# A change to a kernel

A Trainium2 kernel in raw Bass. Each change is traced through the code before it is run; then its result is given, and at the end why.

## The inputs

The reference program's inputs, by name, type and shape:

~~~text
x: float32 [64, 64, 128]
ctx_2048: float32 [64, 64, 256]
mask_BxS2_fk1: float32 [64, 64]
mask_BxS2_if0: int32 [64, 64]
mask_BxS2_ik0: int32 [64, 64]
g_xattn: float32 [4]
g_ffn: float32 [4]
L0_xattn_W_src: float32 [256, 256]
L0_xattn_b_src: float32 [256]
L0_xattn_W_tgt: float32 [128, 128]
L0_xattn_b_tgt: float32 [128]
L0_xattn_W_out: float32 [128, 256]
L0_xattn_b_out: float32 [128]
L0_ffn_wqkv: float32 [2, 128, 1536]
L0_ffn_q_scale: float32 [2, 64]
L0_ffn_k_scale: float32 [2, 64]
L0_ffn_wo: float32 [2, 512, 128]
L0_ffn_ln_g: float32 [2, 128]
L0_ffn_ln_b: float32 [2, 128]
L0_ffn_w1: float32 [2, 128, 682]
L0_ffn_b1: float32 [2, 682]
L0_ffn_w2: float32 [2, 341, 128]
L0_ffn_b2: float32 [2, 128]
L1_xattn_W_in: float32 [128, 128]
L1_xattn_b_in: float32 [128]
L1_xattn_g_res: float32 [128]
L1_xattn_g_init: float32 [256]
L1_ffn_Wg: float32 [128, 8]
L1_ffn_A: float32 [8, 128, 16]
L1_ffn_B: float32 [8, 16, 128]
L2_xattn_b: float32 [1]
L2_ffn_W1: float32 [512, 128]
L2_ffn_b1: float32 [512]
L2_ffn_W2: float32 [128, 512]
L2_ffn_b2: float32 [128]
L3_xattn_w_qkv: float32 [384, 128]
L3_xattn_w_proj: float32 [128, 128]
L3_xattn_b_proj: float32 [128]
L3_ffn_w1: float32 [512, 128]
L3_ffn_conv_w: float32 [512, 1, 3]
L3_ffn_conv_b: float32 [512]
L3_ffn_w2: float32 [128, 512]
~~~

## The kernel

This version passes the check below. Parts that the changes do not touch are left out, as marked.

~~~python
from contextlib import ExitStack
import math
import concourse.bass as bass
from concourse import mybir
ALU = mybir.AluOpType
ACT = mybir.ActivationFunctionType
AX = mybir.AxisListType
F32 = mybir.dt.float32
BF16 = mybir.dt.bfloat16
I32 = mybir.dt.int32
P = 128
D = 128
ROW = 64
B = 64
G = 8
EARLY = 4
VALUES = 3
TILES = B * ROW // P
CTX = 256
HID = 512
INNER = 512
FF, FFC = 341, 3
E, R = 8, 16
LN_EPS = 1e-5
# ... lines 25 to 29 left out
BANK = 512
# ... lines 31 to 35 left out
STAGES = {
# ... lines 37 to 53 left out
    "dve": """
# ... lines 55 to 63 left out
        """.split(),
    "pool": """
        l0a_rstd l0a_part l0f_rstd l0f0n_rstd l0f0_rot l0f0_one l0f0_rstd l0f1n_rstd l0f1_rot l0f1_one
        l0f1_rstd l1a_rstd l1f_rstd l2a_rstd l2f_rstd l2f_xb l3a_rstd l3f_rstd
        """.split(),
    "pick": """
        pick_reach picks
        """.split(),
# ... lines 72 to 77 stand in the diff
        """.split(),
}
PREPARED = {name: at + 1 for at, name in enumerate(STAGES["prep"])}
# ... lines 81 to 83 left out
TILE = "0123456789abcdefghijklmnopqrstuv"
SIDE = "ABCDEFGHIJKLMNOPQRSTUVWXYZ!#$%&*"
# ... lines 86 to 91 stand in the diff
        1111111111111111111111111122222222222222222222222222222222222222222222222222222222222222233333333333
        3333333333333333333333333333333333333333333333333333444444444444444444444444444444444444444444444444
# ... lines 94 to 169 left out
    "pool": """
# ... lines 171 to 175 left out
        ZZpppppppppppppppppp!!qqqqqqqqqqqqqqqqqq##rrrrrrrrrrrrrrrrrr$$ssssssssssssssssss%%tttttttttttttttttt
# ... lines 177 to 185 stand in the diff
l0a_kv 00000000000000000000000000000000 1 l0a_k
# ... lines 187 to 250 left out
for line in BANK_TABLE.strip().splitlines():
    name, of_tile, n, *readers = line.split()
    BANKS[name] = ([int(bank) for bank in of_tile], int(n), readers)
def turns(engine):
# ... lines 255 to 261 stand in the diff
            yield side, SIDE.index(symbol)
def positions(engine):
    stage, at = {}, {}
    for turn, (lane, i) in enumerate(turns(engine)):
# ... lines 266 to 268 left out
    return at
# ... lines 270 to 276 stand in the diff
        next(stages[of], None)
def flamingo_stack(nc, d, out):
    ctx = ExitStack()
    with ctx:
        def sb(name, shape, dt=F32):
            return ctx.enter_context(nc.sbuf_tensor(name, shape, dt))
        semaphores = {}
        def signal(name, s=None):
            name = name if s is None else f"{DONE[PLACES[name][0]]}_{s}"
            if name not in semaphores:
                semaphores[name] = ctx.enter_context(nc.semaphore(name))
            return semaphores[name]
# ... lines 289 to 291 left out
        def bc(ap, axis, n):
            shape = list(ap.shape)
            return ap.unsqueeze(axis).to_broadcast(shape[:axis] + [n] + shape[axis:])
        ident = sb("ident", [P, P])
        ident_bf = sb("ident_bf", [P, P], BF16)
        ones = sb("ones", [P, P])
# ... lines 298 to 304 left out
        part8 = sb("part8", [P, 4])
# ... lines 306 to 312 left out
        rows = sb("rows", [P, TILES * ROW], BF16)
        row_sel = sb("row_sel", [P, 3, P], BF16)
        bias_f = sb("bias_f", [P, BIASES // P])
        mask_f = sb("mask_f", [P, ROW // 2])
# ... lines 317 to 319 left out
        w_src = sb("w_src", [P, 2, 2 * D])
        w_tgt = sb("w_tgt", [P, D])
        w_out = sb("w_out", [P, 2, D])
        b_q = sb("b_q", [P, 1])
        b_k = sb("b_k", [P, 1])
# ... lines 325 to 331 left out
        turn = sb("turn", [P, 2, 2, 2, ROW])
# ... lines 333 to 340 stand in the diff
        tern_sum = sb("tern_sum", [P, 4])
        tern_step = sb("tern_step", [P, 4])
        tern_inv = sb("tern_inv", [P, 4])
        b_t1 = sb("b_t1", [P, HID])
        w_qkv3 = sb("w_qkv3", [P, 3 * D])
        w_proj3 = sb("w_proj3", [P, D])
        gate_in = sb("gate_in", [P, 8])
        gate = sb("gate", [P, 8])
        b_down = sb("b_down", [P, D])
        mask_col = sb("mask_col", [P, TILES])
        bound = sb("bound", [P, 32])
        xin = sb("xin", [P, EARLY, D])
        x = sb("x", [P, G, D])
        ctx_s = sb("ctx_s", [P, EARLY, CTX])
        ctx_t = sb("ctx_t", [P, EARLY, 2, P])
        mask_row = sb("mask_row", [P, EARLY, P])
        v_pair = sb("v_pair", [P, G, 2, 8, 17])
        v_pad = sb("v_pad", [P, VALUES, 2, 16, 32])
        plug = sb("plug", [P, EARLY, ROW])
# ... lines 360 to 368 left out
        ht = sb("ht", [P, G, P])
        ht_shift = sb("ht_shift", [P, G, 2, ROW])
        xt = sb("xt", [P, G, 2, ROW + 2])
# ... lines 372 to 386 left out
        k_part, quant_t = wide_a, wide_b[:, :, BANK:BANK + HID // 2].bitcast(BF16)
# ... lines 388 to 391 left out
        ps_all = ctx.enter_context(nc.psum_tensor("ps_all", [P, 8, BANK], F32))
        plug_dram = nc.dram_tensor("plug_dram", [B, ROW], F32, kind="Internal").ap()
# ... lines 394 to 396 left out
        raw = wide_a[:, G - 2:G, :].rearrange("p g (n h) -> p (g n) h", n=2)
# ... lines 398 to 404 left out
        def bank_of(name, i):
            return BANKS[name][0][i]
        def banks_of(i):
            def ps(name, a=0, n=None):
                bank, banks = bank_of(name, i), BANKS[name][1]
                whole = ps_all[:, bank:bank + banks, :].rearrange("p b w -> p (b w)")
                return whole[:, a:a + (n or banks * BANK)]
            def pair_of_banks(name, n):
                return ps_all[:, bank_of(name, i):bank_of(name, i) + 2, 0:n]
            return ps, pair_of_banks
        def bias_rows(name, n=D, at=0):
            a = BIAS_AT[name] + at
            return rows[:, a:a + n]
        mask_sel, ones3 = (row_sel[:, 0, :], row_sel[:, 1, :]), row_sel[:, 2, :]
# ... lines 419 to 426 stand in the diff
            (b_1, d["b_1"]), (ln_g, d["ln_g"]), (ln_b, d["ln_b"]), (w_2, d["w_2"]),
        ]
        later = [
            (w_in, d["w_in"]), (g_res, d["g_res"]), (g_init, d["g_init"]), (b_down, d["b_down"]), (w_b, d["w_b"]),
            (conv_rep, d["conv_w"]), (b_t1, d["b_t1"]), (w_qkv3, d["w_qkv3"]), (w_proj3, d["w_proj3"]),
        ]
        NOW, SOON, LATER = 16 * len(now), 16 * len(soon), 16 * len(later)
        def settle(eng, count):
# ... lines 435 to 440 stand in the diff
        def _(sp):
            def load_first(i):
                e = i % EARLY
                what = {
                    "xin": (xin[:, e, :], d["x"][i]),
                    "ctx_t": (ctx_t[:, e, :, :], d["ctx_t"][i]),
                    "mask_row": (mask_row[:, e, :], d["mask_f"][i].partition_broadcast(P)),
                    "ctx_s": (ctx_s[:, e, :], d["ctx"][i]),
                }
                for name in FIRST_IN:
                    to, of = what[name]
                    sp.dma_start(to, of).then_inc(signal(f"first_in{e}"), 16)
            def load_plug(i):
                e = i % EARLY
# ... lines 455 to 487 stand in the diff
                    sp.wait_ge(signal(name, s), reached(name, i))
                def other_half(n, values):
                    yield f"{n}_dup"
                    tile(f"{n}_vs")
                    sp.dma_start(values[64:128, 1, 1::2], values[0:64, 0, 1::2]).then_inc(signal(f"{n}_dup{s}"), 16)
                    sp.dma_start(values[0:64, 1, 0::2], values[64:128, 0, 0::2]).then_inc(signal(f"{n}_dup{s}"), 16)
                yield from other_half("l0a", v_pair[:, s, :, :, 0:16])
# ... lines 495 to 499 left out
                sp.dma_start(k_part[:, s, 0:BANK], d["k2"][i]).then_inc(signal(f"second_in{s}"), 16)
                sp.dma_start(v_pair[:, s].rearrange("p b h e -> p (b h e)"), d["v2"][i]).then_inc(
                    signal(f"second_in{s}"), 16)
                yield "first"
                if i + EARLY < TILES:
# ... lines 505 to 507 left out
                    load_first(i + EARLY)
# ... lines 509 to 524 stand in the diff
        def _(pool):
# ... lines 526 to 531 stand in the diff
            for half in range(2):
                gp.drain()
                gp.iota(position[64 * half:64 * half + 64, :], pattern=[[1, 32]], base=32 * half, channel_multiplier=0,
                       allow_small_or_imprecise_dtypes=True)
            gp.drain()
# ... lines 537 to 542 left out
            gp.drain().then_inc(signal("search_made"), 1)
# ... lines 544 to 547 left out
            gp.memset(ln_eps[:], LN_EPS)
            gp.memset(minus_half[:], -0.5)
            gp.memset(minus_round[:], -ROUND)
# ... lines 551 to 557 stand in the diff
                            pattern=[[1, P]], channel_multiplier=-1)
            for b in range(2):
                half = causal[64 * b:64 * b + 64, :]
                gp.drain()
                gp.affine_select(out=half, in_=half, compare_op=ALU.is_ge, fill=NEG, base=0,
                                pattern=[[-1, ROW]], channel_multiplier=1)
            gp.drain()
# ... lines 565 to 570 left out
            gp.drain()
# ... lines 572 to 577 left out
            gp.drain()
# ... lines 579 to 582 left out
            for b in range(2):
                gp.drain()
                gp.iota(patch_row[64 * b:64 * b + 64, :], pattern=[[0, 1]], base=0, channel_multiplier=1,
                       allow_small_or_imprecise_dtypes=True)
            gp.drain()
# ... lines 588 to 593 left out
            gp.drain().then_inc(signal("consts"), 1)
            tt(part16[:], head8[:, 0:4], head8[:, 4:8], ALU.add)
            tt(part8[:], head16[:, 0:4], head16[:, 4:8], ALU.add)
            gp.drain()
            tt(part8[:], part8[:], head16[:, 8:12], ALU.add)
            gp.drain()
            tt(part8[:], part8[:], head16[:, 12:16], ALU.add)
            with_bias = wide_b[:, 0, 0:P // 2].bitcast(BF16)
            gp.memset(with_bias, 1.0)
            gp.drain()
            gp.affine_select(out=with_bias, in_=with_bias, compare_op=ALU.is_ge, fill=0.0, base=-7, pattern=[[0, P]],
                             channel_multiplier=1)
            gp.drain()
            gp.affine_select(out=with_bias, in_=with_bias, compare_op=ALU.is_ge, fill=0.0, base=9, pattern=[[0, P]],
# ... lines 608 to 625 stand in the diff
                def tile(name):
                    pool.wait_ge(signal(name, s), reached(name, i))
# ... lines 628 to 634 stand in the diff
                tt(ctx_rms[:, e:e + 1], ctx_rms[:, e:e + 1], minus_half[:, 0:1], ALU.pow)
                gp.drain()
                gp.tensor_scalar(reach[:, e, :], plug[:, e, :], patch_row[:, 0:1], ctx_rms[:, e:e + 1],
                                 ALU.is_ge, ALU.mult)
                gp.tensor_scalar(decay[:, e, :], plug[:, e, :], patch_row[:, 0:1], 0.0, ALU.subtract, ALU.max
                                 ).then_inc(*done("pick_reach"))
                yield "picks"
                tile("patch_power")
# ... lines 643 to 649 stand in the diff
                gp.drain()
                tt(pick[:, e], bc(reach[:, e, :], 1, 2), bc(own[:], 2, ROW), ALU.mult)
                tt(patches[:, e, :], ctx_s[:, e, 0:D], g_init[:], ALU.mult).then_inc(*done("picks"))
            def chain(i):
# ... lines 654 to 656 left out
                def done(name):
                    return signal(name, s), 1
                def inv_std(n):
                    yield f"{n}_rstd"
                    tile(f"{n}_eps")
                    tt(rstd[:, s:s + 1], rstd[:, s:s + 1], minus_half[:, 0:1], ALU.pow).then_inc(*done(f"{n}_rstd"))
# ... lines 663 to 668 left out
                part = k_part[:, s, 0:BANK].rearrange("p (b j k) -> p b j k", b=2, j=4)
# ... lines 670 to 675 stand in the diff
                    yield f"{n}n_rstd"
                    tile(f"{n}_den")
                    gp.tensor_scalar(rden[:, s, :], den[:, s, :], 1e-24, None, ALU.max)
                    gp.drain()
                    tt(rden[:, s, :], rden[:, s, :], minus_half[:], ALU.pow).then_inc(*done(f"{n}n_rstd"))
                    yield f"{n}_rot"
                    tile(f"{n}_turned")
                    for k in range(4):
                        part = slice(256 * k, 256 * k + 256)
                        n_op = tt(wide_a[:, s, part], wide_a[:, s, part], wide_b[:, s, part], ALU.add)
# ... lines 686 to 697 left out
                if i == 0:
                    pool.wait_ge(signal("prepared"), PREPARED["ends"])
                    settle(pool, "pool_waits")
                tt(x[:, s, :], x[:, s, :], b_down[:], ALU.add).then_inc(*done("l2f_xb"))
                yield from inv_std("l3a")
                yield from inv_std("l3f")
            in_turn("pool", {"pool": chain, "pick": pick_chain})
        @block.scalar
# ... lines 706 to 717 stand in the diff
                if tables[-1] != name:
                    a.preload_act_table_set(name)
                    tables.append(name)
            def patch_chain(i):
                s, e = i % G, i % EARLY
                def tile(name):
                    act.wait_ge(signal(name, s), reached(name, i))
# ... lines 725 to 731 stand in the diff
                use(EXP_SET)
                tile("pick_reach")
                a.activation(decay[:, e, :], decay[:, e, :], ACT.Exp, scale=-PATCH_DT).then_inc(*done("patch_power"))
            def chain(i):
# ... lines 736 to 739 left out
                def done(name):
                    return signal(name, s), 1
                def move(wait, name, to, of, **scaled):
                    yield name
                    tile(wait)
                    if scaled:
                        a.activation(to, of, ACT.Identity, **scaled).then_inc(*done(name))
                    else:
                        a.copy(to, of).then_inc(*done(name))
# ... lines 749 to 759 left out
                def layer(L):
                    n = f"l0f{L}"
                    yield f"{n}_hs"
                    if i == 0:
                        act.wait_ge(signal("weights_soon"), SOON)
# ... lines 765 to 771 left out
                    a.activation(wide_c[:, s, 0:2 * BANK], ps(f"{n}_qk"), ACT.Square).then_inc(*done(f"{n}_sq"))
# ... lines 773 to 821 left out
                a.activation(wide_b[:, s, 0:HID], wide_a[:, s, 0:HID], ACT.Gelu).then_inc(*done("l2f_bent"))
                yield from rounded("l2g", wide_b[:, s, 0:HID], HID)
                yield from whole_numbers("l2g", 4)
                yield from move("l3a_yt", "l3a_ht", ht[:, s, :], ps("l3a_yt", 0, P))
                yield "l3a_q"
# ... lines 827 to 837 stand in the diff
                yield from exps("l3a1", 2 * BANK, 8.0 ** -0.5, wide_a)
# ... lines 839 to 843 left out
                yield from move("l3f_qt", "l3f_qts", xt[:, s, :, 1:ROW + 1],
# ... lines 845 to 847 left out
                a.activation(wide_b[:, s, 0:HID], ps("l3f_hid"), ACT.Tanh, scale=0.5).then_inc(*done("l3f_bent"))
# ... lines 849 to 852 left out
        def _(dve):
            v = nc.vector
            tt, ts, stt = v.tensor_tensor, v.tensor_scalar, v.scalar_tensor_tensor
# ... lines 856 to 861 left out
            v.drain()
            ts(mask_f[:], mask_i[:], -1.0, 1.0, ALU.mult, ALU.add)
            v.drain()
            ts(mask_h[:, 1, :], mask_f[:], NEG, None, ALU.mult)
            tt(bias_f[:], bias_f[:], bias_h[:, 0, :], ALU.subtract)
            v.drain()
            v.tensor_copy(bias_h[:, 1, :], bias_f[:])
            v.drain()
            tt(bias_f[:], bias_f[:], bias_h[:, 1, :], ALU.subtract)
            v.drain()
# ... lines 872 to 874 left out
            ts(last[:], ps_all[:, 0, 0:ROW], -1.0, None, ALU.add)
            v.drain()
            ts(wrap[:], last[:], 0.0, float(ROW), ALU.is_lt, ALU.mult)
            v.drain()
            tt(last[:], last[:], wrap[:], ALU.add)
            v.drain()
            hit = wide_c[:, 0:2, :].rearrange("p g w -> p (g w)")[:, 0:ROW * 32].rearrange("p (l j) -> p l j", l=32)
# ... lines 882 to 887 stand in the diff
            ts(plug_all[:], ps_all[0:B, 0, 0:ROW], -1.0, 0.0, ALU.add, ALU.max)
# ... lines 889 to 899 stand in the diff
            v.drain()
            v.reciprocal(tern_inv[:], tern_step[:])
            v.drain()
            for n, of in ((1, 6), (3, 7)):
                ts(tern_step[:, n:n + 1], tern_step[:, n:n + 1], gate[:, of:of + 1], 1.0 if n == 1 else 0.5,
                   ALU.mult, ALU.mult)
            v.drain().then_inc(signal("setup_dve"), 1)
            dve.wait_ge(signal("pads"), 1)
            def prepare():
                def ready():
                    v.drain().then_inc(signal("prepared"), 1)
                for L in range(2):
                    yield f"turn{L}"
                    dve.wait_ge(signal("weights_soon"), SOON)
# ... lines 914 to 921 left out
                dve.wait_ge(signal("weights_later"), LATER)
# ... lines 923 to 942 left out
            def chain(i):
# ... lines 944 to 947 left out
                def done(name):
                    return signal(name, s), 1
# ... lines 950 to 956 left out
                def above_zero(n, eps=LN_EPS):
                    yield f"{n}_eps"
                    tile(f"{n}_var")
                    ts(rstd[:, s:s + 1], mv[:, s, 1:2], eps, None, ALU.add).then_inc(*done(f"{n}_eps"))
# ... lines 961 to 965 left out
                def centre(n):
                    yield f"{n}_y"
                    tile(f"{n}_var")
                    ts(y[:, s, :], x[:, s, :], mv[:, s, 0:1], None, ALU.subtract).then_inc(*done(f"{n}_y"))
                def less_max(n, of, to, at=0):
# ... lines 971 to 974 left out
                    v.tensor_reduce(most, of, AX.X, ALU.max).then_inc(*done(f"{n}_max"))
                    yield f"{n}_sub"
                    tile(f"{n}_max")
                    tt(to, of, bc(most, 3, of.shape[3]), ALU.subtract).then_inc(*done(f"{n}_sub"))
                def heads8(n, e, to):
# ... lines 980 to 986 left out
                    tt(to.rearrange("p (c m e) -> p m c e", c=4, m=2), of[:, :, :, 0:e], bc(inv, 3, e), ALU.mult).then_inc(*done(f"{n}_o"))
                def update(n, col, of=None):
                    yield f"{n}_x"
                    tile(f"{n}_out")
                    stt(x[:, s, :], ps(f"{n}_out", 0, D), gate[:, col:col + 1], x[:, s, :] if of is None else of,
                        ALU.mult, ALU.add).then_inc(*done(f"{n}_x"))
# ... lines 993 to 1010 left out
                def layer(L):
# ... lines 1012 to 1014 left out
                    v.tensor_reduce(den[:, s, :], wide_c[:, s, 0:2 * BANK].rearrange("p (g e) -> p g e", g=16),
                                    AX.X, ALU.add).then_inc(*done(f"{n}_den"))
# ... lines 1017 to 1029 left out
                    tt(wide_b[:, s, :].rearrange("p (g e) -> p g e", g=16),
                       wide_a[:, s, :].rearrange("p (g e) -> p g e", g=16),
                       bc(rden[:, s, :], 2, ROW), ALU.mult).then_inc(*done(f"{n}_qkn"))
# ... lines 1033 to 1037 left out
                    tt(y[:, s, :], ps(f"{n}_wo", 0, D), y[:, s, :], ALU.add).then_inc(*done(f"{n}_y1"))
# ... lines 1039 to 1056 left out
                    for c in range(FFC):
                        part = slice(c * P, c * P + P)
                        m = stt(wide_a[:, s, part], ps(f"{n}_hid", c * P, P), b_1[:, L, 0, c:c + 1],
                                wide_b[:, s, part], ALU.add, ALU.mult)
# ... lines 1061 to 1063 left out
                    if L == 0:
                        tt(y[:, s, :], ps(f"{n}_out", 0, D), y[:, s, :], ALU.add).then_inc(*done(f"{n}_x"))
                    else:
                        stt(x[:, s, :], ps(f"{n}_out", 0, D), gate[:, 4:5], x[:, s, :], ALU.mult, ALU.add
                            ).then_inc(*done(f"{n}_x"))
                def scores64(n):
# ... lines 1070 to 1076 stand in the diff
                v.bn_aggr(mv[:, s, :], stats[:, s, 0, :]).then_inc(*done("l0a_var"))
                yield from above_zero("l0a")
                yield from normalise("l0a", xin[:, e, :])
# ... lines 1080 to 1083 left out
                stt(kt[:, s, :], ps("l0a_kv", D, P), b_k[:, 0:1], mask_row[:, e, :], ALU.add, ALU.mult
# ... lines 1085 to 1106 left out
                tile("l1f_lg")
                tile("l1f_rstd")
                ts(logits[:, s, :], ps("l1f_lg", P, E), rstd[:, s:s + 1], None, ALU.mult).then_inc(*done("l1f_lgs"))
# ... lines 1110 to 1116 left out
                ts(small[:, s:s + 1], top[:, s, 0:1], top[:, s, 1:2], -0.5, ALU.add, ALU.mult).then_inc(*done("l1f_mid"))
# ... lines 1118 to 1127 left out
                stt(weight[:, s, :], weight[:, s, :], 1.0, rest[:, s, :], ALU.add, ALU.mult).then_inc(*done("l1f_w"))
# ... lines 1129 to 1131 left out
                   ps("l1f_lg", 0, P).rearrange("p (e r) -> p e r", e=E), bc(weight[:, s, :], 2, R), ALU.mult
# ... lines 1133 to 1135 left out
                tt(x[:, s, :], ps("l1f_out", 0, D), x[:, s, :], ALU.add).then_inc(*done("l1f_x"))
# ... lines 1137 to 1143 left out
                stt(x[:, s, :], vtmp[:, s, :], gate[:, 2:3], x[:, s, :], ALU.mult, ALU.add).then_inc(*done("l2a_x"))
# ... lines 1145 to 1153 left out
                yield from absmax("l2g", "l2f_bent", wide_b[:, s, 0:HID], LN_EPS, 1)
# ... lines 1155 to 1158 left out
                stt(x[:, s, :], ps("l2g_out", 0, D), small[:, s:s + 1], x[:, s, :], ALU.mult, ALU.add
                    ).then_inc(*done("l2g_x"))
                yield from statistics("l3a", "l2g_x")
                yield from above_zero("l3a")
# ... lines 1163 to 1172 stand in the diff
                heads = ps("l3a_tt", 0, 2 * P).rearrange("p (h e) -> p h e", h=16)
# ... lines 1174 to 1178 left out
                tt(vtmp[:, s, :].rearrange("p (h e) -> p h e", h=16), heads[:, :, 0:8], bc(rden[:, s, :], 2, 8),
# ... lines 1180 to 1202 left out
        def _(pe):
            mm = nc.tensor.matmul
            pe.wait_ge(signal("search_made"), 1)
            pe.wait_ge(signal("lens_f"), 1)
            mm(ps_all[:, 0, 0:ROW], lens[:], tri[:], start=True, stop=True).then_inc(signal("cum"), 1)
            pe.wait_ge(signal("bound"), 1)
            mm(ps_all[0:32, 0, 0:2 * B], bound[:], ident[:], start=True, stop=True).then_inc(signal("bound_tp"), 1)
            pe.wait_ge(signal("bound_ts"), 1)
            mm(ps_all[0:B, 0, 0:ROW], bound_t[:, 0:B], tri[0:32, :], start=True, stop=False)
# ... lines 1212 to 1219 stand in the diff
            pe.wait_ge(signal("rows_in"), 48)
            held = {}
            past = {"act": -1, "dve": -1}
            places = {lane: positions(lane) for lane in past}
            def chain(i):
                s, e = i % G, i % EARLY
# ... lines 1226 to 1241 left out
                def done(name):
                    return signal(name, s), 1
# ... lines 1244 to 1293 left out
                def layer(L):
# ... lines 1295 to 1299 left out
                    if i == 0:
                        pe.wait_ge(signal("weights_soon"), SOON)
# ... lines 1302 to 1340 left out
                    pe.wait_ge(signal(f"{n}_dup{s}"), loaded(i, 32))
# ... lines 1342 to 1355 left out
                    mm(ps(f"{n}_sh", 0, 64), shift[:], y[:, s, 64:128], start=True, stop=True).then_inc(*done(f"{n}_sh"))
# ... lines 1357 to 1361 left out
                    for half in (1, 0):
                        for c in range(FFC):
                            m = mm(ps(f"{n}_hid", half * BANK + c * P, P), w_1[:, L, half, c, :], ht[:, s, :],
# ... lines 1365 to 1369 left out
                    for c in range(FFC):
                        m = mm(ps(f"{n}_out", 0, D), wide_a[:, s, c * P:c * P + P], w_2[:, L, c, :],
                               start=False, stop=(c == FFC - 1))
                    m.then_inc(*done(f"{n}_out"))
# ... lines 1374 to 1380 stand in the diff
                    m = mm(ps("l0a_kv", D, P), w_src[:, c, 0:D], ctx_t[:, e, c, :], start=(c == 0), stop=(c == 1))
# ... lines 1382 to 1386 left out
                mm(ps("l0a_q", 0, P), w_tgt[:], ht[:, s, :], start=True, stop=True).then_inc(*done("l0a_q"))
# ... lines 1388 to 1396 left out
                pe.wait_ge(signal(f"l0a_dup{s}"), loaded(i, 32))
# ... lines 1398 to 1404 left out
                mm(ps("l0a_out", 0, D), qt[:, s, :], w_out[:, 1, :], start=False, stop=True).then_inc(*done("l0a_out"))
# ... lines 1406 to 1409 left out
                if i == 0:
                    pe.wait_ge(signal("weights_later"), LATER)
                    pe.wait_ge(signal("prepared"), PREPARED["ends"])
                bias_first("l1a_out", "in")
                tile("picks")
                mm(ps("l1a_out", 0, D), pick[:, e, :, :].rearrange("p b t -> p (b t)"), patches[:, e, :],
                   start=False, stop=False)
                tile("l1a_ht")
                mm(ps("l1a_out", 0, D), ht[:, s, :], w_in[:], start=False, stop=True).then_inc(*done("l1a_out"))
                yield from turn_over("l1a_x", "l1f_yt", x[:, s, :])
# ... lines 1420 to 1427 stand in the diff
                tile("l1f_ots")
                mm(ps("l1f_out", 0, D), ht[:, s, :], w_b[:], start=True, stop=True).then_inc(*done("l1f_out"))
# ... lines 1430 to 1433 left out
                pe.wait_ge(signal(f"second_in{s}"), loaded(i, 32))
                scores64("l2a", ht[:, s, :], k_part[:, s, 0:BANK])
                yield from turn_many("l2a_exp", "l2a_pt", wide_b[:, s, 0:BANK], 4)
# ... lines 1437 to 1447 left out
                mm(ps("l2f_hid"), quant_t[:, s, 0:P], tern[:, 0, :], start=True, stop=True).then_inc(
                    *done("l2f_hid"))
                yield from turn_many("l2g_round", "l2g_qt", wide_c[:, s, 0:HID], 4)
                yield from down("l2g", 1)
                yield from turn_over("l3a_y", "l3a_yt", y[:, s, :])
                yield "l3a_qkv"
                take("l3a_qkv")
                tile("l3a_ht")
# ... lines 1456 to 1465 stand in the diff
                    bank = bank_of(name, i)
                    take(name)
                    tile("l3a_part")
                    tile("l3a_q")
                    settle(pe, "pe_waits")
                    for b in range(2):
                        for m in range(2):
                            r = slice(64 * hf + 32 * m, 64 * hf + 32 * m + 32)
                            n_mm = mm(ps_all[64 * b:64 * b + 64, bank + m, :],
                                      qt[r, s, 64 * b:64 * b + 64], k_part[r, s, b * BANK:b * BANK + BANK],
# ... lines 1476 to 1506 left out
                mm(ps("l3a_out", 0, D), qt[:, s, :], w_proj3[:], start=False, stop=True).then_inc(*done("l3a_out"))
# ... lines 1508 to 1521 left out
def rotary_table(np):
    half = np.arange(0, ROW, 2, dtype=np.float32)
# ... lines 1524 to 1532 left out
def laid_out(i):
# ... lines 1534 to 1549 left out
    ctx = i["ctx_2048"].reshape(TILES, P, CTX)
    ctx_t = ctx.reshape(TILES, P, 2, P).transpose(0, 3, 2, 1)
    keys = ctx_t[:, :, 0].reshape(TILES, P, 2, ROW)
# ... lines 1553 to 1555 left out
    v3 = np.zeros((TILES, ROW, 2, 8, 2, 32), np.float32)
# ... lines 1557 to 1610 left out
~~~

## The check

Each version is built for the chip and then run in the instruction-level simulator with its race detector on. The run must end, and the outputs must be finite and agree with the reference within bounds. A version can fail by a data race, a semaphore race, a deadlock, NaN or inf, wrong values, a read of memory that it has not written, or a refusal by the build. The simulator fills memory that was never written with NaN and refuses most reads of bytes that still belong to an earlier tile. The race detector takes semaphore waits and drains, with what follows from them, as order. Queue order serves between TensorE's matmuls and transposes, except in the row-tile case below; on another engine it does not order a compute instruction's write after an earlier compute instruction's read, whatever the distance. It also counts as data races, when nothing orders them, two engines on one PSUM bank and 32-partition quadrant, reads included; two matmuls from different row tiles of one tiling mode into one bank and quadrant; and two Pool instructions in which different Q7 cores both read or both write the same 16 partitions, the cores being counted from each operand's start partition. A wait on an engine's compute instruction covers its earlier compute instructions. Most reads of SBUF or PSUM bytes last written under another tensor's name are refused, padding included.

## Change 1, to the kernel above

~~~diff
--- before.py
+++ after.py
@@ -72,6 +72,9 @@
     "sp": """
         l0a_dup l0f0_dup l0f1_dup second first third store
         """.split(),
+    "load": """
+        later0 later1 later2
+        """.split(),
     "prep": """
         turn0 turn1 ends scaled0 scaled1 scaled2 scaled3 whole0 whole1 whole2 whole3 ternary0 ternary1
         ternary2 ternary3 tap0 tap1 tap2
@@ -86,6 +89,7 @@
 ONCE = "."
 LANES = {"pe": ("pe", None), "act": ("act", "patch"), "dve": ("dve", None), "pool": ("pool", "pick"),
          "sp": ("sp", None)}
+ONCES = {"dve": "prep", "sp": "load"}
 ORDER = {
     "pe": """
         0000000000000000000000000000000000000000000000000000000000000001111111111111111111111111111111111111
@@ -177,9 +181,9 @@
         &&uuuuuuuuuuuuuuuuuu**vvvvvvvvvvvvvvvvvv
         """,
     "sp": """
-        0000000111111122222223333333444444455555556666666777777788888889999999aaaaaaabbbbbbbcccccccdddddddee
-        eeeeefffffffggggggghhhhhhhiiiiiiijjjjjjjkkkkkkklllllllmmmmmmmnnnnnnnooooooopppppppqqqqqqqrrrrrrrssss
-        ssstttttttuuuuuuuvvvvvvv
+        ...0000000111111122222223333333444444455555556666666777777788888889999999aaaaaaabbbbbbbcccccccdddddd
+        deeeeeeefffffffggggggghhhhhhhiiiiiiijjjjjjjkkkkkkklllllllmmmmmmmnnnnnnnooooooopppppppqqqqqqqrrrrrrrs
+        sssssstttttttuuuuuuuvvvvvvv
         """,
 }
 BANK_TABLE = """
@@ -255,7 +259,7 @@
     main, side = LANES[engine]
     for symbol in ORDER[engine].replace("\n", "").replace(" ", ""):
         if symbol == ONCE:
-            yield "prep", 0
+            yield ONCES[engine], 0
         elif symbol in TILE:
             yield main, TILE.index(symbol)
         else:
@@ -270,7 +274,7 @@
 def in_turn(engine, lanes, once=None):
     stages = {(lane, i): part(i) for lane, part in lanes.items() for i in range(TILES)}
     if once:
-        stages["prep", 0] = once
+        stages[ONCES[engine], 0] = once
     for each in stages.values():
         next(each, None)
     for of in turns(engine):
@@ -333,8 +337,8 @@
         w_in = sb("w_in", [P, D])
         g_res = sb("g_res", [P, 1])
         g_init = sb("g_init", [P, D])
-        w_gate = sb("w_gate", [P, E])
-        w_a = sb("w_a", [P, E * R])
+        w_experts = sb("w_experts", [P, E * R + E])
+        w_a, w_gate = w_experts[:, 0:E * R], w_experts[:, E * R:E * R + E]
         w_b = sb("w_b", [P, D])
         tern = sb("tern", [P, 3, HID], BF16)
         w_conv = sb("w_conv", [P, 3, HID])
@@ -419,8 +423,8 @@
         FIRST_IN = ("xin", "ctx_t", "mask_row", "ctx_s")
         FIRST_LOADS = 16 * len(FIRST_IN)
         now = [
-            (gate_in, d["gate_in"]), (w_src, d["w_src"]), (b_k, d["b_k"]), (mask_col, d["mask_col"]),
-            (w_tgt, d["w_tgt"]), (b_q, d["b_q"]), (w_gate, d["w_gate"]), (w_a, d["w_a"]), (w_out, d["w_out"]),
+            (w_src, d["w_src"]), (b_k, d["b_k"]), (mask_col, d["mask_col"]), (w_gate, d["w_gate"]), (w_a, d["w_a"]),
+            (w_tgt, d["w_tgt"]), (b_q, d["b_q"]), (gate_in, d["gate_in"]), (w_out, d["w_out"]),
         ]
         soon = [
             (w_qkv, d["w_qkv"]), (qk_scale, d["qk_scale"]), (rotary, d["rotary"]), (w_o, d["w_o"]), (w_1, d["w_1"]),
@@ -435,6 +439,16 @@
             eng.sem_inc(signal(count), 1)
         def loaded(i, n, slots=G):
             return (i // slots + 1) * n
+        def first_landed(eng, i):
+            if 0 < i < EARLY:
+                eng.wait_ge(signal("first_more"), FIRST_LOADS)
+            else:
+                eng.wait_ge(signal(f"first_in{i % EARLY}"), (i // EARLY + (i % EARLY == 0)) * FIRST_LOADS)
+        def plug_landed(eng, i):
+            if i < EARLY:
+                eng.wait_ge(signal("plug_first"), 32)
+            else:
+                eng.wait_ge(signal(f"plug_in{i % EARLY}"), i // EARLY * 32)
         nc.disable_value_cache = True
         block = ctx.enter_context(nc.Block())
         @block.sync
@@ -455,33 +469,51 @@
                 for b in range(2):
                     sp.dma_start(plug[64 * b:64 * b + 64, e, :], plug_dram[2 * i + b].partition_broadcast(ROW)).then_inc(
                         signal(f"plug_in{e}"), 16)
+            def load_more():
+                e = slice(1, EARLY)
+                what = {
+                    "xin": (xin[:, e, :], d["x"][e].rearrange("i p d -> p i d")),
+                    "ctx_t": (ctx_t[:, e].rearrange("p i a k -> p i (a k)"),
+                              d["ctx_t"][e].rearrange("i p a k -> p i (a k)")),
+                    "mask_row": (mask_row[:, e, :], d["mask_f"][e].partition_broadcast(P)),
+                    "ctx_s": (ctx_s[:, e, :], d["ctx"][e].rearrange("i p d -> p i d")),
+                }
+                for name in FIRST_IN:
+                    to, of = what[name]
+                    sp.dma_start(to, of).then_inc(signal("first_more"), 16)
+            def load_now(which):
+                for to, of in which:
+                    sp.dma_start(to[:], of).then_inc(signal("weights_now"), 16)
             sp.dma_start(lens_i[:], d["lens_t"]).then_inc(signal("lens_in"), 16)
             sp.dma_start(bias_f[:], d["bias"]).then_inc(signal("bias_in"), 16)
             sp.dma_start(mask_f[:], d["mask_f_rows"]).then_inc(signal("bias_in"), 16)
             sp.dma_start(mask_i[:], d["mask_i_rows"]).then_inc(signal("bias_in"), 16)
             load_first(0)
-            for to, of in now:
-                sp.dma_start(to[:], of).then_inc(signal("weights_now"), 16)
-            sp.dma_start(raw, d["tern"]).then_inc(signal("tern_in"), 16)
+            load_now(now[:4])
             sp.wait_ge(signal("bias_split"), 1)
             sp.dma_start(bias_dram.rearrange("n (p j) -> p n j", p=P), bias_h[:]).then_inc(signal("bias_kept"), 16)
             sp.dma_start(mask_dram.rearrange("(m p j) -> p m j", m=2, p=P), mask_h[:]).then_inc(signal("bias_kept"), 16)
+            load_now(now[4:])
+            sp.wait_ge(signal("rows_zero"), 1)
             sp.wait_ge(signal("bias_kept"), 32)
-            sp.wait_ge(signal("consts"), 1)
             sp.dma_start(rows[4:7, 0:BIASES], bias_dram).then_inc(signal("rows_in"), 16)
             sp.dma_start(rows[0:4, :], mask_dram.rearrange("(m w) -> m w", m=4)).then_inc(signal("rows_in"), 16)
             at = BIAS_AT["logit"]
             sp.dma_start(rows[7:10, :].rearrange("p (r k) -> p r k", k=P), bc(bias_dram[:, at:at + P], 1, TILES * ROW // P)
                          ).then_inc(signal("rows_in"), 16)
+            load_more()
             sp.wait_ge(signal("plug_made"), 1)
             sp.dma_start(plug_dram, plug_all[:]).then_inc(signal("plug_kept"), 16)
-            load_first(1)
             sp.wait_ge(signal("plug_kept"), 16)
-            load_plug(0)
-            load_plug(1)
-            for i in range(2, EARLY):
-                load_first(i)
-                load_plug(i)
+            of_first = plug_dram[0:2 * EARLY].rearrange("(i b) k -> b i k", b=2)
+            for b in range(2):
+                sp.dma_start(plug[64 * b:64 * b + 64, :, :], of_first[b].partition_broadcast(ROW)).then_inc(
+                    signal("plug_first"), 16)
+            def load_later():
+                for n in range(3):
+                    yield f"later{n}"
+                    for to, of in later[3 * n:3 * n + 3]:
+                        sp.dma_start(to[:], of).then_inc(signal("weights_later"), 16)
             def chain(i):
                 s = i % G
                 def tile(name):
@@ -509,16 +541,20 @@
                     load_plug(i + EARLY)
                 yield "third"
                 tile("l2f_bent")
+                if i < VALUES:
+                    sp.wait_ge(signal("value_pads"), i + 1)
                 if i >= VALUES:
                     sp.wait_ge(signal("l3a1_pv", (i - VALUES) % G), reached("l3a1_pv", i - VALUES))
-                sp.dma_start(k_part[:, s].rearrange("p (n k) -> p n k", n=8)[:, :, 0:ROW], d["k3"][i]).then_inc(
-                    signal(f"third_in{s}"), 16)
-                sp.dma_start(v_pad[0:64, i % VALUES].rearrange("p b h e -> p (b h e)"), d["v3"][i]).then_inc(
-                    signal(f"third_in{s}"), 16)
+                for b in range(2):
+                    far_half = slice(ROW - ROW * b, P - ROW * b)
+                    sp.dma_start(k_part[:, s].rearrange("p (b j k) -> p b j k", b=2, j=4)[:, b, :, far_half],
+                                 d["k3"][i][:, 4 * b:4 * b + 4, :]).then_inc(signal(f"third_in{s}"), 16)
+                    sp.dma_start(v_pad[far_half, i % VALUES, b].rearrange("p h e -> p (h e)"),
+                                 d["v3"][i][:, HID * b:HID * b + HID]).then_inc(signal(f"third_in{s}"), 16)
                 yield "store"
                 tile("l3f_x")
                 sp.dma_start(out[i], x[:, s, :]).then_inc(signal(f"stored{s}"), 16)
-            in_turn("sp", {"sp": chain})
+            in_turn("sp", {"sp": chain}, load_later())
             for s in range(G):
                 sp.wait_ge(signal(f"stored{s}"), 16 * len(range(s, TILES, G)))
         @block.gpsimd
@@ -526,6 +562,7 @@
             gp = nc.gpsimd
             def tt(o, a, b, op):
                 return gp.tensor_tensor(o, a, b, op)
+            gp.memset(rows[:], 0.0).then_inc(signal("rows_zero"), 1)
             gp.memset(tri[:], 1.0)
             gp.memset(tri_low[:], 1.0)
             gp.memset(ident[:], 0.0)
@@ -551,7 +588,6 @@
             gp.memset(plus_round[:], ROUND)
             gp.memset(ones[:], 1.0)
             gp.memset(row_sel[:], 1.0)
-            gp.memset(rows[:], 0.0)
             gp.memset(top2[:], 3.0e38)
             gp.drain()
             gp.affine_select(out=shift[:], in_=shift[:], compare_op=ALU.not_equal, fill=1.0, base=-1,
@@ -608,18 +644,15 @@
                              channel_multiplier=-1)
             gp.drain()
             tt(row_sel[:, 1, :], row_sel[:, 1, :], with_bias, ALU.add)
-            gp.memset(ht_shift[:], 0.0)
-            gp.memset(xt[:], 0.0)
-            gp.memset(v_pair[:], 1.0)
-            gp.memset(v_pad[:], 0.0)
+            gp.memset(ht_shift[:, :, :, 0:1], 0.0)
+            gp.memset(xt[:, :, :, 0:1], 0.0)
+            gp.memset(xt[:, :, :, ROW + 1:ROW + 2], 0.0)
+            gp.memset(v_pair[:, :, :, :, 16:17], 1.0)
             gp.memset(own[:], 0.0)
             gp.drain()
             for b in range(2):
                 gp.memset(own[64 * b:64 * b + 64, b:b + 1], 1.0)
                 gp.drain()
-            for s in range(VALUES):
-                ends = v_pad[:, s].rearrange("p b (n m) w -> p (b n) (m w)", m=2)
-                gp.memset(ends[:, :, 8:57:48], 1.0)
             gp.drain().then_inc(signal("pads"), 1)
             def pick_chain(i):
                 s, e = i % G, i % EARLY
@@ -628,7 +661,7 @@
                 def done(name):
                     return signal(name, s), 1
                 yield "pick_reach"
-                pool.wait_ge(signal(f"plug_in{e}"), loaded(i, 32, EARLY))
+                plug_landed(pool, i)
                 tile("patch_sq")
                 tt(ctx_rms[:, e:e + 1], ctx_sq[:, e:e + 1], ln_eps[:], ALU.add)
                 gp.drain()
@@ -643,7 +676,7 @@
                 if i == 0:
                     pool.wait_ge(signal("prepared"), PREPARED["ends"])
                     settle(pool, "pool_waits")
-                pool.wait_ge(signal(f"first_in{e}"), loaded(i, FIRST_LOADS, EARLY))
+                first_landed(pool, i)
                 if i >= EARLY:
                     pool.wait_ge(signal("l1a_out", (i - EARLY) % G), reached("l1a_out", i - EARLY))
                 tt(reach[:, e, :], decay[:, e, :], reach[:, e, :], ALU.mult)
@@ -670,6 +703,11 @@
                 for b in range(2):
                     n = tt(part[:, b], bc(kt[:, s, 64 * b:64 * b + 64], 1, 4), bc(part16[:], 2, ROW), ALU.mult)
                 n.then_inc(*done("l0a_part"))
+                if i < VALUES:
+                    ends = v_pad[:, i].rearrange("p b (n m) w -> p (b n) (m w)", m=2)
+                    gp.memset(v_pad[:, i], 0.0)
+                    gp.drain()
+                    gp.memset(ends[:, :, 8:57:48], 1.0).then_inc(signal("value_pads"), 1)
                 yield from inv_std("l0f")
                 for L in range(2):
                     n = f"l0f{L}"
@@ -706,12 +744,11 @@
         def _(act):
             a = nc.scalar
             a.preload_act_table_set(GELU_SET)
+            act.dma_start(raw, d["tern"]).then_inc(signal("tern_in"), 16)
+            for to, of in soon:
+                act.dma_start(to[:], of).then_inc(signal("weights_soon"), 16)
             act.wait_ge(signal("weights_now"), NOW)
             a.activation(gate[:], gate_in[:], ACT.Tanh).then_inc(signal("gates"), 1)
-            for to, of in soon:
-                act.dma_start(to[:], of).then_inc(signal("weights_soon"), 16)
-            for to, of in later:
-                act.dma_start(to[:], of).then_inc(signal("weights_later"), 16)
             act.wait_ge(signal("pads"), 1)
             tables = [GELU_SET]
             def use(name):
@@ -725,7 +762,7 @@
                 def done(name):
                     return signal(name, s), 1
                 yield "patch_sq"
-                act.wait_ge(signal(f"first_in{e}"), loaded(i, FIRST_LOADS, EARLY))
+                first_landed(act, i)
                 a.activation(ctx_dump[:, e, :], ctx_s[:, e, :], ACT.Square, scale=CTX ** -0.5, accum_out=ctx_sq[:, e:e + 1]
                              ).then_inc(*done("patch_sq"))
                 yield "patch_power"
@@ -827,11 +864,12 @@
                 tile("l3a_qkv")
                 a.copy(qt[:, s, :], ps("l3a_qkv", 0, P)).then_inc(*done("l3a_q"))
                 yield "l3a_vs"
-                act.wait_ge(signal(f"third_in{s}"), loaded(i, 32))
-                ends = v_pad[64:128, i % VALUES].rearrange("p b (n m) w -> p (b n) (m w)", m=2)
-                of = ps("l3a_qkv", BANK, 2 * D)[64:128].rearrange("p (n m e) -> p n m e", m=2, e=8)
-                for m in range(2):
-                    n = a.copy(ends[:, :, 48 * m:48 * m + 8], of[:, :, m])
+                act.wait_ge(signal(f"third_in{s}"), loaded(i, 64))
+                for b in range(2):
+                    half = slice(64 * b, 64 * b + 64)
+                    ends = v_pad[half, i % VALUES, b].rearrange("p (n m) (x e) -> p n (m x) e", m=2, e=16)
+                    of = ps("l3a_qkv", BANK, D)[half].rearrange("p (n m e) -> p n m e", m=2, e=8)
+                    n = a.copy(ends[:, :, 0:4:3, 0:8], of)
                 n.then_inc(*done("l3a_vs"))
                 yield from exps("l3a0", 2 * BANK, 8.0 ** -0.5)
                 yield from move("l3a0_pt", "l3a0_pts", wide_c[:, s, 0:2 * BANK], ps("l3a0_pt"))
@@ -882,6 +920,9 @@
             tt(hit, bc(last[:], 1, 32), bc(position[:], 2, ROW), ALU.is_equal)
             v.drain()
             v.tensor_reduce(bound[:], hit, AX.X, ALU.max).then_inc(signal("bound"), 1)
+            dve.wait_ge(signal("tern_in"), 16)
+            v.tensor_reduce(tern_sum[:], raw, AX.X, ALU.add, apply_absolute_value=True)
+            v.drain().then_inc(signal("tern_rows"), 1)
             dve.wait_ge(signal("bound_tp"), 1)
             v.tensor_copy(bound_t[:], ps_all[0:32, 0, 0:2 * B]).then_inc(signal("bound_ts"), 1)
             dve.wait_ge(signal("plug_p"), 1)
@@ -889,11 +930,8 @@
             v.drain().then_inc(signal("plug_made"), 1)
             dve.wait_ge(signal("consts"), 1)
             dve.wait_ge(signal("gate_means"), 1)
-            stt(w_gate[:], ps_all[:, 1, 0:E], -1.0 / D, w_gate[:], ALU.mult, ALU.add)
-            stt(w_a[:], ps_all[:, 2, 0:E * R], -1.0 / D, w_a[:], ALU.mult, ALU.add)
-            dve.wait_ge(signal("tern_in"), 16)
-            v.tensor_reduce(tern_sum[:], raw, AX.X, ALU.add, apply_absolute_value=True)
-            v.drain().then_inc(signal("tern_rows"), 1)
+            stt(w_gate, ps_all[:, 1, 0:E], -1.0 / D, w_gate, ALU.mult, ALU.add)
+            stt(w_a, ps_all[:, 2, 0:E * R], -1.0 / D, w_a, ALU.mult, ALU.add)
             dve.wait_ge(signal("tern_all"), 1)
             dve.wait_ge(signal("gates"), 1)
             ts(tern_step[:], ps_all[:, 0, 0:4], 1.0 / (P * HID), LN_EPS, ALU.mult, ALU.max)
@@ -1070,7 +1108,7 @@
                     return less_max(n, pair_of_banks(f"{n}_sc", 256).rearrange("p m (j k) -> p m j k", j=4),
                                     wide_b[:, s, 0:BANK].rearrange("p (m j k) -> p m j k", m=2, j=4))
                 yield "l0a_st"
-                dve.wait_ge(signal(f"first_in{e}"), loaded(i, FIRST_LOADS, EARLY))
+                first_landed(dve, i)
                 v.bn_stats(stats[:, s, 0, :], xin[:, e, :]).then_inc(*done("l0a_st"))
                 yield "l0a_var"
                 tile("l0a_st")
@@ -1163,10 +1201,12 @@
                 yield from normalise("l3a")
                 yield "l3a_part"
                 tile("l3a_q")
-                dve.wait_ge(signal(f"third_in{s}"), loaded(i, 32))
-                tt(k_part[:, s].rearrange("p (b j k) -> p b j k", b=2, j=4)[:, :, :, ROW:P],
-                   bc(ps("l3a_qkv", P, P).rearrange("p (b k) -> p b k", b=2), 2, 4),
-                   bc(bc(part8[:], 1, 2), 3, ROW), ALU.mult).then_inc(*done("l3a_part"))
+                dve.wait_ge(signal(f"third_in{s}"), loaded(i, 64))
+                keys = k_part[:, s].rearrange("p (b j k) -> p b j k", b=2, j=4)
+                for b in range(2):
+                    n = tt(keys[:, b, :, ROW * b:ROW * b + ROW], bc(ps("l3a_qkv", P + ROW * b, ROW), 1, 4),
+                           bc(part8[:], 2, ROW), ALU.mult)
+                n.then_inc(*done("l3a_part"))
                 for hf in range(2):
                     yield from less_max(f"l3a{hf}", ps(f"l3a{hf}_sc").rearrange("p (m j k) -> p m j k", m=2, j=4),
                                         (wide_b, wide_a)[hf][:, s, :].rearrange("p (m j k) -> p m j k", m=2, j=4), hf)
@@ -1212,8 +1252,8 @@
             mm(ps_all[0:B, 0, 0:ROW], bound_t[:, B:2 * B], tri_low[:], start=False, stop=True).then_inc(signal("plug_p"), 1)
             pe.wait_ge(signal("consts"), 1)
             pe.wait_ge(signal("weights_now"), NOW)
-            mm(ps_all[:, 1, 0:E], ones[:], w_gate[:], start=True, stop=True)
-            mm(ps_all[:, 2, 0:E * R], ones[:], w_a[:], start=True, stop=True).then_inc(signal("gate_means"), 1)
+            mm(ps_all[:, 1, 0:E], ones[:], w_gate, start=True, stop=True)
+            mm(ps_all[:, 2, 0:E * R], ones[:], w_a, start=True, stop=True).then_inc(signal("gate_means"), 1)
             pe.wait_ge(signal("tern_rows"), 1)
             mm(ps_all[:, 0, 0:4], ones[:], tern_sum[:], start=True, stop=True).then_inc(signal("tern_all"), 1)
             pe.wait_ge(signal("setup_dve"), 1)
@@ -1374,7 +1414,7 @@
                 yield "l0a_kv"
                 take("l0a_kv")
                 mm(ps("l0a_kv", 0, D), ones3, bias_rows("v"), start=True, stop=False)
-                pe.wait_ge(signal(f"first_in{e}"), loaded(i, FIRST_LOADS, EARLY))
+                first_landed(pe, i)
                 for c in range(2):
                     mm(ps("l0a_kv", 0, D), ctx_t[:, e, c, :], w_src[:, c, D:2 * D], start=False, stop=(c == 1))
                 for c in range(2):
@@ -1420,8 +1460,7 @@
                 yield "l1f_lg"
                 take("l1f_lg")
                 tile("l1f_ht")
-                mm(ps("l1f_lg", P, E), ht[:, s, :], w_gate[:], start=True, stop=True)
-                mm(ps("l1f_lg", 0, P), ht[:, s, :], w_a[:], start=True, stop=True).then_inc(*done("l1f_lg"))
+                mm(ps("l1f_lg", 0, P + E), ht[:, s, :], w_experts[:], start=True, stop=True).then_inc(*done("l1f_lg"))
                 yield from turn_over("l1f_o", "l1f_ot", vtmp[:, s, :])
                 yield "l1f_out"
                 take("l1f_out")
@@ -1456,10 +1495,8 @@
                 settle(pe, "pe_waits")
                 for q in range(2):
                     mm(ps("l3a_qkv", q * P, P), w_qkv3[:, q * D:q * D + D], ht[:, s, :], start=True, stop=True)
-                for b in range(2):
-                    m = mm(ps_all[64:128, bank_of("l3a_qkv", i) + 1, b * D:b * D + D], ht[:, s, 64 * b:64 * b + 64],
-                           w_qkv3[:, 2 * D:3 * D], start=True, stop=True)
-                m.then_inc(*done("l3a_qkv"))
+                mm(ps("l3a_qkv", BANK, D), ht[:, s, :], w_qkv3[:, 2 * D:3 * D], start=True, stop=True).then_inc(
+                    *done("l3a_qkv"))
                 for hf in range(2):
                     name = f"l3a{hf}_sc"
                     yield name
~~~

### Trace

1. The diff, in order.
- A "load" stage list, `ONCES`, three dots before the SP order, and `ONCES[engine]` in `turns` and `in_turn`.
- `w_experts` [128,136] replaces `w_a` and `w_gate`, which become views.
- `now` is reordered; `first_landed` and `plug_landed` are new, with semaphores `first_more` and `plug_first`.
- SP: `load_more`, `load_now` in two parts, `rows_zero` in place of `consts`, one plug load per half, `load_later`; the third load is split by b, 64 counts, with `value_pads`.
- Pool: `rows` memset first; narrower memsets of `ht_shift`, `xt`, `v_pair`; `v_pad` set up in the chain.
- ACT: issues `tern` and `soon` first, `later` gone; `l3a_vs` copies by half.
- DVE: the `tern_sum` reduce and `tern_rows` move before `bound_tp`; `l3a_part` by half.
- PE: one matmul for `l1f_lg`, one 128-row value matmul.

2. Does the SP once-lane run out or skip? The three dots give `later0..2`. `in_turn` primes the generator to `later0`; each dot runs three loads, so 9 DMAs of 16 make 144, and `LATER` = 16*9 = 144. That agrees.

3. Is the experts tensor complete before its first read? The DMAs fill `w_gate` and `w_a` through `to[:]` on views, columns 128 to 135 and 0 to 127. DVE's two `stt` cover both ranges in place, and PE waits for `setup_dve` before the chains. The matmul output is 136 fp32, within one bank, and the readers still use `P, E` and `0, P`. Closed.

4. Do the first-load counts hold? FIRST_LOADS = 64. Tile 0 waits `first_in0` >= 64. Tiles 1 to 3 wait `first_more` >= 64, all four DMAs. Tile 4 waits `first_in0` >= (1+1)*64 = 128, its second load. Tile 5 waits `first_in1` >= 64, its first load on that semaphore. Tile 31 has e = 3: 7*64, after loads for tiles 7, 11, ..., 31, which are seven. Plug: tile 4 waits `plug_in0` >= 32, and tiles 0 to 3 wait `plug_first` >= 32, two DMAs. All agree.

5. Does replacing `consts` by `rows_zero` leave the rows DMAs loose? The only thing they overwrite is the memset of `rows`, and that very memset carries `.then_inc(signal("rows_zero"), 1)`. Closed.

6. Third load: `value_pads` rises by 1 in Pool's chain for tiles 0, 1, 2 after memset, drain, memset. SP waits `i + 1`. Far half for b = 0 is 64:128, for b = 1 is 0:64; keys go to the same columns, and the own half lands at `ROW * b` on DVE and partitions 64b on ACT. So key position and value partition agree. Four DMAs make 64, matched by both printed `loaded(i, 64)`. The view `"p (n m) (x e) -> p n (m x) e"` has strides 64, 16, 1; picks 0 and 3 give offsets 0 and 48, as `48 * m` did. ACT writes after `third_in`, hence after Pool's memset.

7. Narrower memsets: `v_pair` keeps ones only in column 16, `ht_shift` column 0, `xt` columns 0 and 65. Whether every other byte is written before a matmul reads it depends on lines left out; the printed duplicates write `[64:128, 1, 1::2]` and `[0:64, 1, 0::2]`. Nothing printed shows a matmul's read of the rest, so this stays open and weighs little.

8. The moved `tern_rows` deserves its chain of waits. DVE now runs, in order:
- `.then_inc(signal("bound"), 1)`
- `dve.wait_ge(signal("tern_in"), 16)`, reduce of `raw` into `tern_sum`, `v.drain().then_inc(signal("tern_rows"), 1)`
- wait `bound_tp`, copy `bound_t`, inc `bound_ts`
- wait `plug_p`, `ts(plug_all[:], ps_all[0:B, 0, 0:ROW], ...)`, drain, inc `plug_made`.

The source `raw` lies in `wide_a` slots 6 and 7 and the DMA is now the first on ACT; `tern_in` covers it.

9. PE runs: the matmul that incs `plug_p`, into `ps_all[0:B, 0, 0:ROW]`; wait `consts`; wait `weights_now`; two matmuls to banks 1 and 2, inc `gate_means`; wait `tern_rows`; `mm(ps_all[:, 0, 0:4], ones[:], tern_sum[:], start=True, stop=True)`. The last one writes bank 0, partitions 0 to 127, columns 0 to 3. DVE reads bank 0, partitions 0 to 63, columns 0 to 63, after `plug_p`. What puts PE's write after DVE's read?

10. Before the change, `tern_rows` came from a drain later than the `plug_all` read, so `tern_rows` >= 1 implied the read had finished. Now it is reached before `bound_ts`, which PE had already waited for, so on reaching the `tern_rows` wait the value is already 1 and the wait orders nothing new.

11. Could another wait stand in? `weights_now` needs nine SP DMAs. The last five, `load_now(now[4:])`, follow SP's wait for `bias_split` and precede its wait for `plug_made`, so they do not imply the plug read. `consts` comes from Pool's constant builders, in whose printed lines no wait for DVE's plug read appears; some lines there are left out. `gate_means` is PE's own. `setup_dve` comes after the matmul. The printed lines therefore leave DVE's read and PE's write of bank 0 concurrent.

12. The consequence on the memory: the Trainium skill's PSUM page says TensorE writing and VectorE reading one bank and quadrant at once collide, with no stall by the hardware. Quadrants 0 and 1 are shared here, and columns 0 to 3 are the same bytes. The `start=True` write would also replace the plug counts of columns 0 to 3. The race detector judges order by waits, so actual time distance does not excuse it. The later DVE read of `ps_all[:, 0, 0:4]` after `tern_all` is ordered.

13. Weighing: step 8's move makes `tern_rows` useless as the guard on bank 0, and this pair occurs in setup, before any tile, on every schedule. The open point in step 7 would come later and rests on unseen lines. The forecast is a data race reported between the `plug_all` read and the `tern_all` matmul.

Verdict before the run: it fails with a data race (chance of passing: 6 in 100).

### Result

The version failed with a data race.

~~~text
PsumBankConflict: PSUM bank conflict (core 0): DVE READ(ps_all) and the earlier PE WRITE(ps_all) both use PSUM bank 0, partitions 0-31, and nothing orders them: the earlier instruction is PE instruction #7 and engine DVE is only synchronized with PE instructions through #4.
Prior Instruction I-14920 :  PE Matmult wait:S[tern_rows]>=1 out=[dt.float32@ps_all_set:[[4096, 128], [1, 4]]] in=[dt.float32@tern_sum_set:[[4, 128], [1, 4]], dt.float32@ones_set:[[128, 128], [1, 128]]] start_tensor_calc=True stop_tensor_calc=True tile_size=(128, 128) tile_position=(0, 0)  update:S[tern_all]++1
Current Instruction I-6940 : DVE TensorScalarPtr wait:S[plug_p]>=1 out=[dt.float32@wide_c_set+2528:[[8320, 64], [1, 64]]] in=[dt.float32@ps_all_set:[[4096, 64], [1, 64]], -1, 0] op0=AluOpType.add reverse0=False op1=AluOpType.max reverse1=False apply_transpose=False is_tensor_scalar_addr=False is_scalar_tensor_tensor=False is_tensor_tensor_scan=False negate_second_output=False 
~~~

## Trying a fix

Steps 8 to 11 found this fault: the DVE READ I-6940, waiting for plug_p, and the PE WRITE I-14920, waiting for tern_rows, meet unordered in bank 0, partitions 0-31. PE needs a wait that follows the plug read; plug_made, raised by the drain behind it, supplies that and keeps the early reduce.

~~~diff
--- before.py
+++ after.py
@@ -1256,4 +1256,5 @@
             mm(ps_all[:, 2, 0:E * R], ones[:], w_a, start=True, stop=True).then_inc(signal("gate_means"), 1)
             pe.wait_ge(signal("tern_rows"), 1)
+            pe.wait_ge(signal("plug_made"), 1)
             mm(ps_all[:, 0, 0:4], ones[:], tern_sum[:], start=True, stop=True).then_inc(signal("tern_all"), 1)
             pe.wait_ge(signal("setup_dve"), 1)
~~~

The drain that raises plug_made completes after the read into plug_all, so the matmul into columns 0 to 3 can no longer meet it. No cycle arises: plug_made needs plug_p, which PE raised earlier, and has one increment, so both its waits ask for 1. Every remaining bank 0 access in the printed setup has a wait. The risk left is a second fault in the chains, such as a byte that the narrower memsets leave unwritten; this weighs less than the cure. Chance of passing: 79 in 100.

The patched version passed the check.

The run confirms that ordering PE's ternary sum after the plug read removes the race, and no second fault showed; the patched version was not run on a chip. It cures the fault and keeps the early reduce. It gives up any overlap of that matmul with the plug read and the drain behind it. Moving the reduce and its drain back behind the read would be another cure, but would undo that line of the change.

## Why change 1 failed

The deciding rule, that two engines may not use one bank and quadrant without order between them, comes from the check; the Trainium skill's PSUM page states it for the hardware. Before the change, the drain that raised `tern_rows` stood behind the plug read, so one wait covered both.

A chip would be harmed if the accesses met: the page gives wrong data and `PSUM_COLLISION`, and an early write would replace plug counts.

The trace in hindsight. The forecast was right. Steps 8 to 10 decided it. Recounted: nine `later` loads of 16 give 144, tile 4 needs 128 on `first_in0`, tile 31 needs 7*64 = 448, and the third load counts 64. Step 11 rested on left-out Pool lines for `consts`; the message settles that, since PE's write, which follows the waits for `consts` and `weights_now`, ran before DVE's read. Step 7 left the narrower memsets open; the patched version keeps them and passed, so the check accepts them.

To carry over. When a semaphore's increment is moved earlier on its engine, list which earlier instructions its wait used to cover, and check every reuse of a PSUM bank and quadrant, or of other bytes, that relied on that cover.
